# Second-layer matmuls of the Fourier MLP: middle tile moved from a split low-precision path to half-array fp32 matmuls, with PSUM banks for stages C and D laid out anew

A Trainium2 kernel in raw Bass, reviewed for correctness before it was run.

## The reference

~~~python
import numpy as np
import jax
import jax.numpy as jnp
def _softmax(x, axis=-1):
    return jax.nn.softmax(x, axis=axis)
def _gelu(x):
    return jax.nn.gelu(x, approximate=True)
def _silu(x):
    return jax.nn.silu(x)
def _sigmoid(x):
    return jax.nn.sigmoid(x)
def _layernorm(x, axis=-1, eps=1e-5):
    m = jnp.mean(x, axis=axis, keepdims=True)
    v = jnp.var(x, axis=axis, keepdims=True)
    return (x - m) / jnp.sqrt(v + eps)
def _scatter_add(tgt, idx, src, axis=0):
    return tgt.at[idx].add(src)
def _segment_sum(src, seg, n):
    return jax.ops.segment_sum(src, seg, n)
kernel_name = 'mk_conv_seq_d1_conv_nhwc768_1b4fcf'
def setup_inputs(seed: int = 0):
    np.random.seed(seed)
    _w = jnp.asarray
    def _rec_inputs():
        import jax
        import jax.numpy as jnp
        _gk = jax.random.key(seed)
        x = -4.65e-05 + 0.9999 * jax.random.normal(jax.random.fold_in(_gk, 1), (4, 128, 128, 768), jnp.float32)
        return x
    x = _rec_inputs()
    def _L0_conv_setup():
        import jax, jax.numpy as jnp
        import numpy as np
        HIDDEN = 768
        NUM_BLOCKS = 8
        BLOCK = HIDDEN // NUM_BLOCKS
        FACTOR = 1
        LAMBDA = 0.01
        SCALE = 0.02
        def _softshrink(v, lam):
            return jnp.sign(v) * jnp.maximum(jnp.abs(v) - lam, 0.0)
        key = jax.random.key(seed)
        k0, k1, k2, k3, k4 = jax.random.split(key, 5)
        B, H, W, C = (4, 128, 128, HIDDEN)
        x = jax.random.normal(k0, (B, H, W, C), dtype=jnp.float32)
        w1 = SCALE * jax.random.normal(k1, (2, NUM_BLOCKS, BLOCK, BLOCK * FACTOR), dtype=jnp.float32)
        b1 = SCALE * jax.random.normal(k2, (2, NUM_BLOCKS, BLOCK * FACTOR), dtype=jnp.float32)
        w2 = SCALE * jax.random.normal(k3, (2, NUM_BLOCKS, BLOCK * FACTOR, BLOCK), dtype=jnp.float32)
        b2 = SCALE * jax.random.normal(k4, (2, NUM_BLOCKS, BLOCK), dtype=jnp.float32)
        return {'x': x, 'w1': w1, 'b1': b1, 'w2': w2, 'b2': b2}
    _L0_conv_all = _L0_conv_setup()
    _L0_conv_in = {k: v for k, v in _L0_conv_all.items() if k in ('w1', 'b1', 'w2', 'b2', )}
    del _L0_conv_all
    return {
        "x": x,
        "L0_conv_w1": _L0_conv_in["w1"],
        "L0_conv_b1": _L0_conv_in["b1"],
        "L0_conv_w2": _L0_conv_in["w2"],
        "L0_conv_b2": _L0_conv_in["b2"],
    }
def reference(x, L0_conv_w1, L0_conv_b1, L0_conv_w2, L0_conv_b2):
    import jax
    import jax.numpy as jnp
    def _L0_conv_ref(x, w1, b1, w2, b2):
        import jax, jax.numpy as jnp
        import numpy as np
        HIDDEN = 768
        NUM_BLOCKS = 8
        BLOCK = HIDDEN // NUM_BLOCKS
        FACTOR = 1
        LAMBDA = 0.01
        SCALE = 0.02
        def _softshrink(v, lam):
            return jnp.sign(v) * jnp.maximum(jnp.abs(v) - lam, 0.0)
        bias = x
        dtype = x.dtype
        B, H, W, C = x.shape
        xf = jnp.fft.rfft2(x.astype(jnp.float32), axes=(1, 2), norm='ortho')
        xf = xf.reshape(B, H, W // 2 + 1, NUM_BLOCKS, BLOCK)
        xr, xi = (xf.real, xf.imag)
        o1r = jax.nn.relu(jnp.einsum('bhwni,nio->bhwno', xr, w1[0]) - jnp.einsum('bhwni,nio->bhwno', xi, w1[1]) + b1[0])
        o1i = jax.nn.relu(jnp.einsum('bhwni,nio->bhwno', xi, w1[0]) + jnp.einsum('bhwni,nio->bhwno', xr, w1[1]) + b1[1])
        o2r = jnp.einsum('bhwni,nio->bhwno', o1r, w2[0]) - jnp.einsum('bhwni,nio->bhwno', o1i, w2[1]) + b2[0]
        o2i = jnp.einsum('bhwni,nio->bhwno', o1i, w2[0]) + jnp.einsum('bhwni,nio->bhwno', o1r, w2[1]) + b2[1]
        o = jnp.stack([o2r, o2i], axis=-1)
        o = _softshrink(o, LAMBDA)
        xc = jax.lax.complex(o[..., 0], o[..., 1]).reshape(B, H, W // 2 + 1, C)
        out = jnp.fft.irfft2(xc, s=(H, W), axes=(1, 2), norm='ortho')
        return out.astype(dtype) + bias
    def _gn(v, G=32, eps=1e-5):
        B_, H_, W_, C_ = v.shape
        g = v.reshape(B_, H_, W_, G, C_ // G)
        m = jnp.mean(g, axis=(1, 2, 4), keepdims=True)
        s = jnp.var(g, axis=(1, 2, 4), keepdims=True)
        return ((g - m) / jnp.sqrt(s + eps)).reshape(v.shape)
    def _ln_c(v, eps=1e-6):
        m = jnp.mean(v, axis=-1, keepdims=True)
        s = jnp.var(v, axis=-1, keepdims=True)
        return (v - m) / jnp.sqrt(s + eps)
    def _ln_t(v, eps=1e-5):
        m = jnp.mean(v, axis=-1, keepdims=True)
        s = jnp.var(v, axis=-1, keepdims=True)
        return (v - m) / jnp.sqrt(s + eps)
    def _to_tokens(v):
        B_, H_, W_, C_ = v.shape
        return v.reshape(B_, H_ * W_, C_)
    def _from_tokens(t, like):
        return t.reshape(like.shape)
    x = _L0_conv_ref(x, L0_conv_w1, L0_conv_b1, L0_conv_w2, L0_conv_b2)
    return x
_drawn_inputs = setup_inputs
def setup_inputs(seed=0):
    import zlib
    import numpy as np
    out = dict(_drawn_inputs(seed))
    spreads = {}
    factors = {'L0_conv_b1': 8.0}
    for name, (base, spread) in spreads.items():
        noise = np.random.default_rng([zlib.crc32(name.encode()), seed]).standard_normal(out[name].shape)
        drawn = base * np.exp(spread * noise) if base else spread * noise
        out[name] = jnp.asarray(drawn.astype(out[name].dtype))
    for name, factor in factors.items():
        out[name] = (out[name] * factor).astype(out[name].dtype)
    return out
~~~

## The kernel before

This version passed the check below.

~~~python
from contextlib import ExitStack
import numpy as np
import concourse.bass as bass
from concourse import mybir
F32 = mybir.dt.float32
F32R = mybir.dt.float32r
ALU = mybir.AluOpType
ACT = mybir.ActivationFunctionType
IMAGES, SIZE, HIDDEN, BLOCKS = 4, 128, 768, 8
BLOCK = HIDDEN // BLOCKS
UNITS = IMAGES * BLOCKS
HALF = SIZE // 2
LAMBDA = 0.01
FW_EVEN, FW_ODD, FH, IH, FLIP_RE, FLIP_IM, IW_COS, IW_SIN = (slice(SIZE * i, SIZE * (i + 1)) for i in range(8))
STEPS = [(0, HALF)] + [(k, k + 1) for k in range(1, HALF - 1, 2)] + [(HALF - 1,)]
NS = len(STEPS)
A_SLOTS = 4
NA = SIZE // A_SLOTS
CHUNK = 4
NQ = BLOCK // CHUNK
RING = 3
LAG = RING - 1
F_SLOTS = [(0, HALF + 1), (HALF + 1, SIZE)]
FQ = len(F_SLOTS)
NF = NQ * FQ
PIECES = [(1, 16), (17, 32), (33, 48), (49, HALF - 1)]
ROWS = [[(0, 17), (112, 128)], [(17, 33), (96, 112)], [(33, 49), (80, 96)], [(49, 80)]]
NP = len(PIECES)
FOLD_ROWS = 8
NFOLD = 2 * NP
NROWS = sum(map(len, ROWS))
A_ORDER = [g for i in range(NA // 2) for g in (i, NA - 1 - i)]
SEGMENTS = [(0, 0, BLOCK, 0, 0), (0, BLOCK, SIZE, 1, 0), (1, 0, HALF, 1, SIZE - BLOCK), (1, HALF, SIZE, 0, 0),
            (2, 0, BLOCK - HALF, 0, HALF), (2, BLOCK - HALF, SIZE, 1, 0)]
W2_COLUMNS = [tile * 2 * BLOCK for tile, *_ in SEGMENTS]
NEGATED = [(BLOCK, SIZE, 0), (0, HALF, 2 * BLOCK), (BLOCK - HALF, HALF, 4 * BLOCK), (HALF, SIZE, 4 * BLOCK)]
def constants():
    k = np.arange(SIZE)
    cos = np.cos(2 * np.pi * np.outer(k, k) / SIZE)
    sin = np.sin(2 * np.pi * np.outer(k, k) / SIZE)
    kw = np.arange(1, HALF)
    even = np.zeros((SIZE, SIZE))
    even[:, 0], even[:, 1] = cos[:, 0], cos[:, HALF]
    even[:, 2::2], even[:, 3::2] = cos[:, kw], -sin[:, kw]
    odd = np.zeros((SIZE, SIZE))
    odd[:, 0:-2:2], odd[:, 1:-2:2] = sin[:, kw], cos[:, kw]
    odd[:, -2], odd[:, -1] = cos[:, 0], cos[:, HALF]
    fh = np.concatenate([cos[:HALF + 1], sin[HALF + 1:]])
    fh[[0, HALF]] /= 2
    ih = np.concatenate([cos[:, :HALF + 1], -sin[:, HALF + 1:]], axis=1)
    iw_cos, iw_sin = np.zeros((SIZE, SIZE)), np.zeros((SIZE, SIZE))
    iw_cos[-2], iw_cos[-1] = cos[0], cos[HALF]
    iw_sin[-2], iw_sin[-1] = -cos[0], -cos[HALF]
    iw_cos[0:-2:2], iw_cos[1:-2:2] = 2 * cos[kw], -2 * sin[kw]
    iw_sin[0:-2:2], iw_sin[1:-2:2] = -2 * sin[kw], -2 * cos[kw]
    flip = np.eye(SIZE)[(-k) % SIZE]
    scale = 1.0 / SIZE
    parts = [even * scale, odd * scale, fh, ih, (np.eye(SIZE) + flip) / 2, (np.eye(SIZE) - flip) / 2,
             iw_cos * scale, iw_sin * scale]
    return np.concatenate(parts, axis=1).astype(np.float32)
def fourier_mlp(nc, x, w1, b1, w2, b2, dft, out):
    with ExitStack() as ctx:
        def sb(name, shape, dtype=F32):
            return ctx.enter_context(nc.sbuf_tensor(name, shape, dtype))
        def sem(name):
            return ctx.enter_context(nc.semaphore(name))
        xs = [sb(f"x{i}", [SIZE, SIZE, BLOCK]) for i in range(2)]
        spectrum = sb("spectrum", [SIZE, SIZE * (SIZE + 2)])
        U = spectrum[:, :].rearrange("p (s j) -> p s j", j=SIZE + 2)
        columns = [sb(f"columns{i}", [BLOCK, 2, SIZE, 2]) for i in range(2)]
        mixed = [sb(f"mixed{i}", [SIZE, 2, 2 * BLOCK]) for i in range(2)]
        hidden = [sb(f"hidden{i}", [SIZE, 2, SIZE]) for i in range(2)]
        hidden_high, hidden_low = ([sb(f"hidden_{x}{i}", [SIZE, SIZE], F32R) for i in range(2)] for x in ("high", "low"))
        relu1 = [sb(f"relu1_{i}", [SIZE, SIZE]) for i in range(2)]
        excess = [sb(f"excess{i}", [SIZE, BLOCK, 4]) for i in range(2)]
        real_kw = sb("real_kw", [SIZE, BLOCK, 4])
        sums_high, sums_low = (sb(f"sums_{x}", [SIZE, RING, SIZE, CHUNK], F32R) for x in ("high", "low"))
        doubled = sb("doubled", [SIZE, FOLD_ROWS, BLOCK])
        mats = sb("mats", [SIZE, 6 * SIZE])
        iw_high, iw_low = (sb(f"iw_{x}", [SIZE, 2, SIZE], F32R) for x in ("high", "low"))
        w1t = [sb(f"w1t{i}", [BLOCK, 3 * BLOCK]) for i in range(2)]
        w2t = [sb(f"w2t{i}", [SIZE, 6 * BLOCK]) for i in range(2)]
        w2_high, w2_low = (sb(f"w2_{x}", [SIZE, 4 * BLOCK], F32R) for x in ("high", "low"))
        over = sb("over", [SIZE, 1])
        b1t = [sb(f"b1t{i}", [SIZE, 3]) for i in range(2)]
        LOW_ROW = 32
        b2t = [sb(f"b2t{i}", [LOW_ROW + 1, 2 * BLOCK]) for i in range(2)]
        b2_high = sb("b2_high", [LOW_ROW + 1, 2 * BLOCK], F32R)
        b2_parts = sb("b2_parts", [SIZE, 2 * BLOCK], F32R)
        picks = sb("picks", [SIZE, SIZE], F32R)
        psum = ctx.enter_context(nc.psum_tensor("psum", [SIZE, 8, 512], F32))
        def bank(i, p=SIZE, n=512):
            return psum[0:p, i, 0:n]
        E_BANKS, F_BANKS = 3, [0, 1, 7]
        F_LAST = {NF - 3: 4, NF - 2: 5, NF - 1: 0}
        AHEAD = 2
        def bank_a(at):
            return bank(2 + at if at < AHEAD else 4 + at % 4, BLOCK)
        def bank_b(s):
            return bank(s % 2, SIZE, 4 * BLOCK).rearrange("p (k y) -> p k y", k=2)
        def bank_c(s):
            outer = bank(2 + s % 2, SIZE, 2 * SIZE)
            return [outer[:, 0:SIZE], bank(6 + s % 2, SIZE, SIZE), outer[:, SIZE:]]
        def bank_d(s):
            return bank(4 + s % 2, SIZE, 4 * BLOCK)
        def parts_d(s, rows):
            return bank_d(s).rearrange("p (q c) -> p c q", c=BLOCK)[:, :, 0:rows]
        bank_flip = bank(6, SIZE, 2 * BLOCK).rearrange("p (k c) -> p k c", k=2)
        def bank_e(q):
            return bank(4 + q % E_BANKS).rearrange("p (c h) -> p h c", h=SIZE)
        def bank_f(q, j):
            lo, hi = F_SLOTS[j]
            k = q * FQ + j
            return bank(F_LAST.get(k, F_BANKS[k % len(F_BANKS)]), SIZE, (hi - lo) * CHUNK).rearrange("p (h c) -> p h c", c=CHUNK)
        x_loaded = [[sem(f"x_loaded{i}_{p}") for p in range(NP)] for i in range(2)]
        x_folded = [sem(f"x_folded{i}") for i in range(2)]
        x_stored = [sem(f"x_stored{i}") for i in range(2)]
        w_loaded = [sem(f"w_loaded{i}") for i in range(2)]
        W_LOADS = 1 + 3 * len(SEGMENTS) + 2
        mats_loaded, iw_loaded = sem("mats_loaded"), sem("iw_loaded")
        iw_split = sem("iw_split")
        padding_set = sem("padding_set")
        w_negated, w2_split = sem("w_negated"), sem("w2_split")
        high_done, relu1_done, low_done = sem("high_done"), sem("relu1_done"), sem("low_done")
        u_zeroed = sem("u_zeroed")
        gathered = sem("gathered")
        a_done, a_copied = sem("a_done"), sem("a_copied")
        b_done, b_copied = sem("b_done"), sem("b_copied")
        c_done, relu_done = sem("c_done"), sem("relu_done")
        d_done, excess_done, shrunk = sem("d_done"), sem("excess_done"), sem("shrunk")
        b2_split = sem("b2_split")
        flip_done, flip_copied = sem("flip_done"), sem("flip_copied")
        e_done, high_copied, low_copied = sem("e_done"), sem("high_copied"), sem("low_copied")
        f_done, f_added = sem("f_done"), sem("f_added")
        pool_steps, dve_sums = sem("pool_steps"), sem("dve_sums")
        unfold_even, unfolded = sem("unfold_even"), sem("unfolded")
        block = ctx.enter_context(nc.Block())
        PAIRS = UNITS // 2
        PER_IMAGE = BLOCKS // 2
        def channels(m, par):
            return bass.ds((m % PER_IMAGE) * (2 * BLOCK) + par * BLOCK, BLOCK)
        def pixels(t, m, par):
            return t[m // PER_IMAGE].rearrange("h w c -> w h c")[:, :, channels(m, par)]
        def mirrored(t, lo, hi):
            return t[:, SIZE - hi:SIZE - lo + 1, :][:, ::-1, :]
        def tiles(s):
            return 3 if len(STEPS[s]) == 2 else 2
        @block.sync
        def _(sp):
            def load_x(m, par):
                src = pixels(x, m, par)
                for p, rows in enumerate(ROWS):
                    for lo, hi in rows:
                        sp.dma_start(xs[par][:, lo:hi, :], src[:, lo:hi, :]).then_inc(x_loaded[par][p], 16)
            def load_w(m, par):
                blk = (m % PER_IMAGE) * 2 + par
                def put(dst, src):
                    sp.dma_start(dst, src).then_inc(w_loaded[par], 16)
                put(w1t[par][:, BLOCK:].rearrange("p (r o) -> p r o", r=2), w1[:, blk].rearrange("r i o -> i r o"))
                for (tile, lo, hi, r, c), col in zip(SEGMENTS, W2_COLUMNS):
                    rows = slice(c, c + hi - lo)
                    for half in range(2):
                        put(w2t[par][lo:hi, col + half * BLOCK:col + (half + 1) * BLOCK], w2[half ^ r, blk, rows])
                    with nc.allow_non_contiguous_dma(reason="a bias on each partition"):
                        put(b1t[par][lo:hi, tile:tile + 1], b1[r, blk, rows].unsqueeze(1))
                for row in (0, LOW_ROW):
                    put(b2t[par][row:row + 1, :].rearrange("p (r c) -> p r c", r=2), b2[:, blk].unsqueeze(0))
            def store(m, par):
                dst = pixels(out, m, par)
                for i, rows in enumerate(ROWS):
                    sp.wait_ge(unfolded, (m * 2 + par) * NP + (i + 1))
                    for lo, hi in rows:
                        sp.dma_start(dst[:, lo:hi, :], xs[par][:, lo:hi, :]).then_inc(x_stored[par], 16)
            sp.dma_start(mats[:, :], dft[:, 0:6 * SIZE]).then_inc(mats_loaded, 16)
            sp.dma_start(excess[0][:, :, :].rearrange("p a b -> p (a b)")[:, 0:2 * SIZE],
                         dft[:, 6 * SIZE:]).then_inc(iw_loaded, 16)
            load_x(0, 0)
            load_w(0, 0)
            load_x(0, 1)
            load_w(0, 1)
            with sp.Fori(0, PAIRS - 1) as m:
                for par in range(2):
                    store(m, par)
                    sp.wait_ge(x_stored[par], (m + 1) * (16 * NROWS))
                    load_x(m + 1, par)
                    load_w(m + 1, par)
            for par in range(2):
                store(PAIRS - 1, par)
            for par in range(2):
                sp.wait_ge(x_stored[par], PAIRS * 16 * NROWS)
        @block.gpsimd
        def _(pool):
            def fold(m, par):
                t = xs[par]
                steps = (m * 2 + par - 1) * (2 * NFOLD)
                for i in range(NFOLD):
                    lo, hi = i * FOLD_ROWS + 1, min((i + 1) * FOLD_ROWS, HALF - 1)
                    if i % 2 == 0:
                        pool.wait_ge(x_loaded[par][i // 2], (m + 1) * (16 * len(ROWS[i // 2])))
                    up, down, twice = t[:, lo:hi + 1, :], mirrored(t, lo, hi), doubled[:, 0:hi + 1 - lo]
                    if i > 0:
                        pool.wait_ge(x_folded[par], m * NFOLD + i)
                    pool.tensor_tensor(twice, down, down, ALU.add).then_inc(pool_steps, 1)
                    pool.tensor_tensor(up, up, down, ALU.add).then_inc(pool_steps, 1)
                    ends = t[:, 0:1] if i == 0 else t[:, HALF:HALF + 1]
                    if i in (0, NFOLD - 1):
                        pool.tensor_tensor(ends, ends, ends, ALU.add)
                    pool.wait_ge(pool_steps, steps + 2 * (i + 1))
                    pool.tensor_tensor(down, up, twice, ALU.subtract).then_inc(x_folded[par], 1)
            fold(0, 1)
            with pool.Fori(1, PAIRS) as m:
                for par in range(2):
                    pool.wait_ge(x_folded[1 - par], (m + par) * NFOLD)
                    fold(m, par)
        @block.scalar
        def _(act):
            def gather(s):
                dst, k = columns[s % 2], len(STEPS[s])
                if s == 0:
                    for r, j in enumerate((0, SIZE)):
                        last = act.activation(dst[:, :, :, r], U[0:BLOCK, :, j:j + 2].rearrange("p s k -> p k s"), ACT.Copy)
                else:
                    j = 2 * STEPS[s][0]
                    last = act.activation(dst[:, 0:k], U[0:BLOCK, :, j:j + 2 * k].rearrange("p s (k r) -> p k s r", r=2),
                                          ACT.Copy)
                last.then_inc(gathered, 1)
            with act.Fori(0, PAIRS) as m:
                for par in range(2):
                    n = m * 2 + par
                    for i, g in enumerate(A_ORDER):
                        act.wait_ge(a_done, n * NA + (i + 1))
                        src = bank_a(i).rearrange("p (s j) -> p s j", s=A_SLOTS)
                        lo = g * A_SLOTS
                        if lo < HALF:
                            last = act.activation(U[0:BLOCK, lo:lo + A_SLOTS, 0:SIZE], src, ACT.Copy)
                        elif lo == HALF:
                            act.activation(U[0:BLOCK, lo:lo + 1, 0:SIZE], src[:, 0:1], ACT.Copy)
                            last = act.activation(U[0:BLOCK, lo + 1:lo + A_SLOTS, 2:SIZE + 2], src[:, 1:], ACT.Copy)
                        else:
                            last = act.activation(U[0:BLOCK, lo:lo + A_SLOTS, 2:SIZE + 2], src, ACT.Copy)
                        last.then_inc(a_copied, 1)
                    act.wait_ge(u_zeroed, n + 2)
                    act.wait_ge(a_copied, n * NA + NA)
                    gather(0)
                    gather(1)
                    act.wait_ge(w_loaded[par], (m + 1) * W_LOADS * 16)
                    for s in range(NS + 2):
                        if s < NS:
                            k = len(STEPS[s])
                            act.wait_ge(b_done, n * NS + (s + 1))
                            act.activation(mixed[s % 2][:, 0:k], bank_b(s)[:, 0:k], ACT.Copy).then_inc(b_copied, 1)
                            if s + 2 < NS:
                                gather(s + 2)
                        if 1 <= s <= NS:
                            t = s - 1
                            act.wait_ge(c_done, n * NS + (t + 1))
                            act.activation(hidden_high[t % 2][:, :], bank_c(t)[1], ACT.Relu,
                                           bias=b1t[par][:, 1:2]).then_inc(high_done, 1)
                            for tile in range(0, tiles(t), 2):
                                last = act.activation(hidden[t % 2][:, tile // 2], bank_c(t)[tile], ACT.Relu,
                                                      bias=b1t[par][:, tile:tile + 1])
                            last.then_inc(relu_done, 1)
                        if s >= 2:
                            t = s - 2
                            rows = 2 * len(STEPS[t])
                            act.wait_ge(d_done, n * NS + (t + 1))
                            if t >= 2:
                                act.wait_ge(shrunk, n * NS + (t - 1))
                            act.activation(excess[t % 2][:, :, 0:rows], parts_d(t, rows), ACT.Relu,
                                           bias=over[:, 0:1]).then_inc(excess_done, 1)
                    act.wait_ge(flip_done, n + 1)
                    act.activation(U[:, 0:BLOCK, SIZE:].rearrange("p c k -> p k c"), bank_flip,
                                   ACT.Copy).then_inc(flip_copied, 1)
                    for q in range(NQ):
                        act.wait_ge(e_done, n * NQ + (q + 1))
                        act.activation(sums_high[:, q % RING], bank_e(q), ACT.Copy).then_inc(high_copied, 1)
        @block.vector
        def _(dve):
            for t in (w2_high, w2_low):
                dve.memset(t[HALF:SIZE, 0:2 * BLOCK].bitcast(F32), 0.0).then_inc(padding_set, 1)
                dve.memset(t[0:HALF, 2 * BLOCK:].bitcast(F32), 0.0).then_inc(padding_set, 1)
            dve.memset(over[:, :], -LAMBDA).then_inc(padding_set, 1)
            dve.memset(b2_parts[:, :].bitcast(F32), 0.0).then_inc(padding_set, 1)
            dve.memset(picks[:, :].bitcast(F32), 0.0).then_inc(padding_set, 1)
            dve.wait_ge(padding_set, 7)
            for row in (0, LOW_ROW):
                dve.memset(picks[row:row + 1, :].bitcast(F32), 1.0).then_inc(padding_set, 1)
            iw = excess[0][:, :, :].rearrange("p a b -> p (a b)")[:, 0:2 * SIZE].rearrange("p (a b) -> p a b", a=2)
            dve.wait_ge(iw_loaded, 16)
            dve.tensor_copy(iw_high[:, :, :], iw).then_inc(iw_split, 1)
            dve.wait_ge(iw_split, 1)
            dve.tensor_tensor(iw_low[:, :, :], iw, iw_high[:, :, :], ALU.subtract).then_inc(iw_split, 1)
            t = xs[0]
            for i, (lo, hi) in enumerate(PIECES):
                up, down = t[:, lo:hi + 1, :], mirrored(t, lo, hi)
                dve.wait_ge(x_loaded[0][i], 16 * len(ROWS[i]))
                dve.tensor_tensor(up, up, down, ALU.add).then_inc(dve_sums, 1)
                ends = t[:, 0:1] if i == 0 else t[:, HALF:HALF + 1]
                if i in (0, NP - 1):
                    dve.tensor_tensor(ends, ends, ends, ALU.add)
                dve.wait_ge(dve_sums, i + 1)
                dve.scalar_tensor_tensor(down, down, -2.0, up, op0=ALU.mult, op1=ALU.add).then_inc(x_folded[0], 2)
            dve.memset(U[0:BLOCK, HALF + 1:SIZE, 0:2], 0.0).then_inc(u_zeroed, 1)
            with dve.Fori(0, PAIRS) as m:
                for par in range(2):
                    n = m * 2 + par
                    x_unit = xs[par]
                    dve.memset(U[0:BLOCK, 0:HALF + 1, SIZE:SIZE + 2], 0.0).then_inc(u_zeroed, 1)
                    dve.wait_ge(w_loaded[par], (m + 1) * W_LOADS * 16)
                    w1_im = slice(0, BLOCK)
                    dve.tensor_scalar(w1t[par][:, w1_im], w1t[par][:, 2 * BLOCK:], -1.0, None,
                                      ALU.mult).then_inc(w_negated, 1)
                    for lo, hi, col in NEGATED:
                        part = w2t[par][lo:hi, col:col + BLOCK]
                        dve.tensor_scalar(part, part, -1.0, None, ALU.mult).then_inc(w_negated, 1)
                    dve.wait_ge(w_negated, (n + 1) * (1 + len(NEGATED)))
                    halves = [(slice(0, HALF), slice(0, 2 * BLOCK)), (slice(HALF, SIZE), slice(2 * BLOCK, 4 * BLOCK))]
                    for rows, cols in halves:
                        dve.tensor_copy(w2_high[rows, cols], w2t[par][rows, 2 * BLOCK:4 * BLOCK]).then_inc(w2_split, 1)
                    dve.tensor_copy(b2_parts[0:1, :], b2t[par][0:1, :]).then_inc(b2_split, 1)
                    dve.tensor_copy(b2_high[LOW_ROW:, :], b2t[par][LOW_ROW:, :]).then_inc(b2_split, 1)
                    dve.wait_ge(b2_split, n * 3 + 2)
                    dve.tensor_tensor(b2_parts[LOW_ROW:LOW_ROW + 1, :], b2t[par][LOW_ROW:, :], b2_high[LOW_ROW:, :],
                                      ALU.subtract).then_inc(b2_split, 1)
                    dve.wait_ge(w2_split, n * 4 + 2)
                    for rows, cols in halves:
                        dve.tensor_tensor(w2_low[rows, cols], w2t[par][rows, 2 * BLOCK:4 * BLOCK], w2_high[rows, cols],
                                          ALU.subtract).then_inc(w2_split, 1)
                    for s in range(NS + 1):
                        if s < NS:
                            dve.wait_ge(high_done, n * NS + (s + 1))
                            dve.tensor_scalar(relu1[s % 2][:, :], bank_c(s)[1], b1t[par][:, 1:2], 0.0,
                                              ALU.add, ALU.max).then_inc(relu1_done, 1)
                            dve.wait_ge(relu1_done, n * NS + (s + 1))
                            dve.tensor_tensor(hidden_low[s % 2][:, :], relu1[s % 2][:, :], hidden_high[s % 2][:, :],
                                              ALU.subtract).then_inc(low_done, 1)
                        if s > 0:
                            t, kws = s - 1, STEPS[s - 1]
                            rows = 2 * len(kws)
                            dve.wait_ge(excess_done, n * NS + (t + 1))
                            j = 2 * kws[0]
                            dst = real_kw[:, :, :] if t == 0 else U[:, 0:BLOCK, j:j + rows]
                            dve.scalar_tensor_tensor(dst, parts_d(t, rows), LAMBDA, excess[t % 2][:, :, 0:rows], op0=ALU.add,
                                                     op1=ALU.min).then_inc(shrunk, 1)
                    for q in range(NQ + LAG):
                        if q < NQ:
                            dve.wait_ge(high_copied, n * NQ + (q + 1))
                            dve.tensor_tensor(sums_low[:, q % RING], bank_e(q), sums_high[:, q % RING],
                                              ALU.subtract).then_inc(low_copied, 1)
                        if q >= LAG:
                            c = (q - LAG) * CHUNK
                            for j, (lo, hi) in enumerate(F_SLOTS):
                                dve.wait_ge(f_done, n * NF + ((q - LAG) * FQ + (j + 1)))
                                part = x_unit[:, lo:hi, c:c + CHUNK]
                                dve.scalar_tensor_tensor(part, part, 0.5, bank_f(q - LAG, j), op0=ALU.mult,
                                                         op1=ALU.add).then_inc(f_added, 1)
                    dve.wait_ge(f_added, n * NF + NF)
                    for i in range(NP + 1):
                        if i < NP:
                            lo, hi = PIECES[i]
                            dve.tensor_tensor(x_unit[:, lo:hi + 1, :], x_unit[:, lo:hi + 1, :], mirrored(x_unit, lo, hi),
                                              ALU.add).then_inc(unfold_even, 1)
                        if i > 0:
                            lo, hi = PIECES[i - 1]
                            dve.wait_ge(unfold_even, n * NP + i)
                            dve.scalar_tensor_tensor(mirrored(x_unit, lo, hi), mirrored(x_unit, lo, hi), -2.0,
                                                     x_unit[:, lo:hi + 1, :], op0=ALU.mult,
                                                     op1=ALU.add).then_inc(unfolded, 1)
        @block.tensor
        def _(pe):
            def mat(columns):
                return mats[:, columns]
            def stage_a(m, par, n, first, end):
                for at, g in list(enumerate(A_ORDER))[first:end]:
                    if at % (NA // NP) == 0:
                        pe.wait_ge(x_folded[par], m * NFOLD + 2 * (at // (NA // NP) + 1))
                    if at >= AHEAD + 4:
                        pe.wait_ge(a_copied, n * NA + (at - 3))
                    if at == 3:
                        pe.wait_ge(f_added, n * NF)
                    for i in range(A_SLOTS):
                        slot = g * A_SLOTS + i
                        last = pe.matmul(bank_a(at)[:, i * SIZE:(i + 1) * SIZE], xs[par][:, slot, :],
                                         mat(FW_EVEN if slot <= HALF else FW_ODD), start=True, stop=True)
                    last.then_inc(a_done, 1)
            def stage_b(par, n, s):
                if s == 0:
                    pe.wait_ge(w_negated, (n + 1) * (1 + len(NEGATED)))
                    pe.wait_ge(f_added, n * NF)
                if s >= 2:
                    pe.wait_ge(b_copied, n * NS + (s - 1))
                pe.wait_ge(gathered, n * NS + (s + 1))
                for k in range(len(STEPS[s])):
                    re, im = columns[s % 2][:, k, :, 0], columns[s % 2][:, k, :, 1]
                    pe.matmul(bank_b(s)[:, k], re, w1t[par][:, BLOCK:], start=True, stop=False)
                    last = pe.matmul(bank_b(s)[:, k], im, w1t[par][:, :2 * BLOCK], start=False, stop=True)
                last.then_inc(b_done, 1)
            def stage_c(n, s):
                pe.wait_ge(b_copied, n * NS + (s + 1))
                if s >= 2:
                    pe.wait_ge(relu_done, n * NS + (s - 1))
                    pe.wait_ge(relu1_done, n * NS + (s - 1))
                flat = mixed[s % 2][:, :, :].rearrange("p k y -> p (k y)")
                for tile in range(tiles(s)):
                    last = pe.matmul(bank_c(s)[tile], flat[:, tile * SIZE:(tile + 1) * SIZE], mat(FH),
                                     start=True, stop=True)
                last.then_inc(c_done, 1)
            def stage_d(par, n, s):
                if s == 0:
                    pe.wait_ge(w2_split, n * 4 + 4)
                    pe.wait_ge(b2_split, n * 3 + 3)
                pe.wait_ge(relu_done, n * NS + (s + 1))
                pe.wait_ge(low_done, n * NS + (s + 1))
                if s >= 2:
                    pe.wait_ge(shrunk, n * NS + (s - 1))
                one, both = 2 * BLOCK, len(STEPS[s]) * 2 * BLOCK
                h, high, low, w, sums_d = hidden[s % 2], hidden_high[s % 2], hidden_low[s % 2], w2t[par], bank_d(s)
                bias = b2_parts[:, :].unsqueeze(1).broadcast_to([SIZE, len(STEPS[s]), 2 * BLOCK])
                pe.matmul(sums_d[:, 0:both].rearrange("p (k o) -> p k o", o=2 * BLOCK), picks[:, :], bias, start=True, stop=False)
                pe.matmul(sums_d[:, 0:both], high[:, :], w2_high[:, 0:both], start=False, stop=False)
                pe.matmul(sums_d[:, 0:both], low[:, :], w2_high[:, 0:both], start=False, stop=False)
                pe.matmul(sums_d[:, 0:both], high[:, :], w2_low[:, 0:both], start=False, stop=False)
                last = pe.matmul(sums_d[:, 0:one], h[:, 0], w[:, 0:one], start=False, stop=both == one)
                if both > one:
                    last = pe.matmul(sums_d[:, one:both], h[:, 1], w[:, 2 * one:], start=False, stop=True)
                last.then_inc(d_done, 1)
            def flip(n):
                pe.wait_ge(shrunk, n * NS + 1)
                pe.matmul(bank_flip, mat(FLIP_RE), real_kw[:, :, 0::2].rearrange("p c k -> p k c"), start=True, stop=False)
                pe.matmul(bank_flip, mat(FLIP_IM), real_kw[:, :, 1::2].rearrange("p c k -> p k c"), start=False, stop=True).then_inc(flip_done, 1)
            def stage_e(n, q):
                if q == 0:
                    pe.wait_ge(shrunk, n * NS + NS)
                    pe.wait_ge(flip_copied, n + 1)
                for i in range(CHUNK):
                    last = pe.matmul(bank_e(q)[:, :, i], U[:, q * CHUNK + i, 2:], mat(IH), start=True, stop=True)
                last.then_inc(e_done, 1)
            def stage_f(n, q):
                pe.wait_ge(low_copied, n * NQ + (q + 1))
                for j, (lo, hi) in enumerate(F_SLOTS):
                    k = q * FQ + j
                    if k == NF - 1:
                        pe.wait_ge(f_added, n * NF + (NF - 5))
                    elif k >= len(F_BANKS) and k not in F_LAST:
                        pe.wait_ge(f_added, n * NF + (k - len(F_BANKS) + 1))
                    high, low = sums_high[:, q % RING, lo:hi], sums_low[:, q % RING, lo:hi]
                    pe.matmul(bank_f(q, j), iw_high[:, j], high, start=True, stop=False)
                    pe.matmul(bank_f(q, j), iw_high[:, j], low, start=False, stop=False)
                    pe.matmul(bank_f(q, j), iw_low[:, j], high, start=False, stop=True).then_inc(f_done, 1)
            pe.wait_ge(iw_split, 2)
            pe.wait_ge(mats_loaded, 16)
            pe.wait_ge(padding_set, 9)
            with pe.Fori(0, PAIRS) as m:
                for par in range(2):
                    n = m * 2 + par
                    stage_a(m, par, n, AHEAD * par, NA)
                    for s in range(NS + 2):
                        if s < NS:
                            stage_b(par, n, s)
                        if 1 <= s <= NS:
                            stage_c(n, s - 1)
                        if s >= 2:
                            stage_d(par, n, s - 2)
                    flip(n)
                    if par == 0:
                        stage_a(m, 1, n + 1, 0, AHEAD)
                    for q in range(NQ + LAG):
                        if q < NQ:
                            stage_e(n, q)
                        if q >= LAG:
                            stage_f(n, q - LAG)
INPUTS = ["x", "L0_conv_w1", "L0_conv_b1", "L0_conv_w2", "L0_conv_b2"]
def kernel(**inputs):
    import concourse.bacc as bacc
    from concourse.bass_utils import run_bass_kernel_spmd
    nc = bacc.Bacc("TRN2", target_bir_lowering=False, num_devices=1, dynamic_dma_scratch_size=1024)
    arrays = {name: np.ascontiguousarray(inputs[name]) for name in INPUTS}
    arrays["dft"] = constants()
    args = [nc.dram_tensor(name, a.shape, F32, kind="ExternalInput").ap() for name, a in arrays.items()]
    out = nc.dram_tensor("out", arrays["x"].shape, F32, kind="ExternalOutput").ap()
    fourier_mlp(nc, *args, out)
    result = run_bass_kernel_spmd(nc, [arrays], core_ids=[0])
    return result.results[0]["out"]
~~~

## The change

The middle hidden tile holds 64 channels of each of two frequencies. Instead of splitting it and its weights into high and low float32r parts with zero padding, the kernel keeps it in fp32 and multiplies each 64-partition half by its own weights. Each frequency gets its own PSUM bank, so the two half-array matmuls never share a bank. Stage C gives up its double buffering to free those banks, and ScalarE loses one activation per step while VectorE loses the splitting work.

~~~diff
--- before.py
+++ after.py
@@ -69,19 +69,17 @@
         U = spectrum[:, :].rearrange("p (s j) -> p s j", j=SIZE + 2)
         columns = [sb(f"columns{i}", [BLOCK, 2, SIZE, 2]) for i in range(2)]
         mixed = [sb(f"mixed{i}", [SIZE, 2, 2 * BLOCK]) for i in range(2)]
         hidden = [sb(f"hidden{i}", [SIZE, 2, SIZE]) for i in range(2)]
-        hidden_high, hidden_low = ([sb(f"hidden_{x}{i}", [SIZE, SIZE], F32R) for i in range(2)] for x in ("high", "low"))
-        relu1 = [sb(f"relu1_{i}", [SIZE, SIZE]) for i in range(2)]
+        middle = [sb(f"middle{i}", [SIZE, SIZE]) for i in range(2)]
         excess = [sb(f"excess{i}", [SIZE, BLOCK, 4]) for i in range(2)]
         real_kw = sb("real_kw", [SIZE, BLOCK, 4])
         sums_high, sums_low = (sb(f"sums_{x}", [SIZE, RING, SIZE, CHUNK], F32R) for x in ("high", "low"))
         doubled = sb("doubled", [SIZE, FOLD_ROWS, BLOCK])
         mats = sb("mats", [SIZE, 6 * SIZE])
         iw_high, iw_low = (sb(f"iw_{x}", [SIZE, 2, SIZE], F32R) for x in ("high", "low"))
         w1t = [sb(f"w1t{i}", [BLOCK, 3 * BLOCK]) for i in range(2)]
         w2t = [sb(f"w2t{i}", [SIZE, 6 * BLOCK]) for i in range(2)]
-        w2_high, w2_low = (sb(f"w2_{x}", [SIZE, 4 * BLOCK], F32R) for x in ("high", "low"))
         over = sb("over", [SIZE, 1])
         b1t = [sb(f"b1t{i}", [SIZE, 3]) for i in range(2)]
         LOW_ROW = 32
         b2t = [sb(f"b2t{i}", [LOW_ROW + 1, 2 * BLOCK]) for i in range(2)]
@@ -98,14 +96,15 @@
             return bank(2 + at if at < AHEAD else 4 + at % 4, BLOCK)
         def bank_b(s):
             return bank(s % 2, SIZE, 4 * BLOCK).rearrange("p (k y) -> p k y", k=2)
         def bank_c(s):
-            outer = bank(2 + s % 2, SIZE, 2 * SIZE)
-            return [outer[:, 0:SIZE], bank(6 + s % 2, SIZE, SIZE), outer[:, SIZE:]]
+            outer = bank(2, SIZE, 2 * SIZE)
+            return [outer[:, 0:SIZE], bank(3, SIZE, SIZE), outer[:, SIZE:]]
         def bank_d(s):
-            return bank(4 + s % 2, SIZE, 4 * BLOCK)
+            pair = psum[:, 4 + 2 * (s % 2):6 + 2 * (s % 2), :].rearrange("p k n -> p (k n)")
+            return pair.rearrange("p (q n) -> p q n", q=4)[:, :, 0:BLOCK]
         def parts_d(s, rows):
-            return bank_d(s).rearrange("p (q c) -> p c q", c=BLOCK)[:, :, 0:rows]
+            return bank_d(s).rearrange("p q c -> p c q")[:, :, 0:rows]
         bank_flip = bank(6, SIZE, 2 * BLOCK).rearrange("p (k c) -> p k c", k=2)
         def bank_e(q):
             return bank(4 + q % E_BANKS).rearrange("p (c h) -> p h c", h=SIZE)
         def bank_f(q, j):
@@ -119,10 +118,10 @@
         W_LOADS = 1 + 3 * len(SEGMENTS) + 2
         mats_loaded, iw_loaded = sem("mats_loaded"), sem("iw_loaded")
         iw_split = sem("iw_split")
         padding_set = sem("padding_set")
-        w_negated, w2_split = sem("w_negated"), sem("w2_split")
-        high_done, relu1_done, low_done = sem("high_done"), sem("relu1_done"), sem("low_done")
+        w_negated = sem("w_negated")
+        middle_done = sem("middle_done")
         u_zeroed = sem("u_zeroed")
         gathered = sem("gathered")
         a_done, a_copied = sem("a_done"), sem("a_copied")
         b_done, b_copied = sem("b_done"), sem("b_copied")
@@ -253,10 +252,8 @@
                                 gather(s + 2)
                         if 1 <= s <= NS:
                             t = s - 1
                             act.wait_ge(c_done, n * NS + (t + 1))
-                            act.activation(hidden_high[t % 2][:, :], bank_c(t)[1], ACT.Relu,
-                                           bias=b1t[par][:, 1:2]).then_inc(high_done, 1)
                             for tile in range(0, tiles(t), 2):
                                 last = act.activation(hidden[t % 2][:, tile // 2], bank_c(t)[tile], ACT.Relu,
                                                       bias=b1t[par][:, tile:tile + 1])
                             last.then_inc(relu_done, 1)
@@ -275,15 +272,12 @@
                         act.wait_ge(e_done, n * NQ + (q + 1))
                         act.activation(sums_high[:, q % RING], bank_e(q), ACT.Copy).then_inc(high_copied, 1)
         @block.vector
         def _(dve):
-            for t in (w2_high, w2_low):
-                dve.memset(t[HALF:SIZE, 0:2 * BLOCK].bitcast(F32), 0.0).then_inc(padding_set, 1)
-                dve.memset(t[0:HALF, 2 * BLOCK:].bitcast(F32), 0.0).then_inc(padding_set, 1)
             dve.memset(over[:, :], -LAMBDA).then_inc(padding_set, 1)
             dve.memset(b2_parts[:, :].bitcast(F32), 0.0).then_inc(padding_set, 1)
             dve.memset(picks[:, :].bitcast(F32), 0.0).then_inc(padding_set, 1)
-            dve.wait_ge(padding_set, 7)
+            dve.wait_ge(padding_set, 3)
             for row in (0, LOW_ROW):
                 dve.memset(picks[row:row + 1, :].bitcast(F32), 1.0).then_inc(padding_set, 1)
             iw = excess[0][:, :, :].rearrange("p a b -> p (a b)")[:, 0:2 * SIZE].rearrange("p (a b) -> p a b", a=2)
             dve.wait_ge(iw_loaded, 16)
@@ -312,29 +306,18 @@
                                       ALU.mult).then_inc(w_negated, 1)
                     for lo, hi, col in NEGATED:
                         part = w2t[par][lo:hi, col:col + BLOCK]
                         dve.tensor_scalar(part, part, -1.0, None, ALU.mult).then_inc(w_negated, 1)
-                    dve.wait_ge(w_negated, (n + 1) * (1 + len(NEGATED)))
-                    halves = [(slice(0, HALF), slice(0, 2 * BLOCK)), (slice(HALF, SIZE), slice(2 * BLOCK, 4 * BLOCK))]
-                    for rows, cols in halves:
-                        dve.tensor_copy(w2_high[rows, cols], w2t[par][rows, 2 * BLOCK:4 * BLOCK]).then_inc(w2_split, 1)
                     dve.tensor_copy(b2_parts[0:1, :], b2t[par][0:1, :]).then_inc(b2_split, 1)
                     dve.tensor_copy(b2_high[LOW_ROW:, :], b2t[par][LOW_ROW:, :]).then_inc(b2_split, 1)
                     dve.wait_ge(b2_split, n * 3 + 2)
                     dve.tensor_tensor(b2_parts[LOW_ROW:LOW_ROW + 1, :], b2t[par][LOW_ROW:, :], b2_high[LOW_ROW:, :],
                                       ALU.subtract).then_inc(b2_split, 1)
-                    dve.wait_ge(w2_split, n * 4 + 2)
-                    for rows, cols in halves:
-                        dve.tensor_tensor(w2_low[rows, cols], w2t[par][rows, 2 * BLOCK:4 * BLOCK], w2_high[rows, cols],
-                                          ALU.subtract).then_inc(w2_split, 1)
                     for s in range(NS + 1):
                         if s < NS:
-                            dve.wait_ge(high_done, n * NS + (s + 1))
-                            dve.tensor_scalar(relu1[s % 2][:, :], bank_c(s)[1], b1t[par][:, 1:2], 0.0,
-                                              ALU.add, ALU.max).then_inc(relu1_done, 1)
-                            dve.wait_ge(relu1_done, n * NS + (s + 1))
-                            dve.tensor_tensor(hidden_low[s % 2][:, :], relu1[s % 2][:, :], hidden_high[s % 2][:, :],
-                                              ALU.subtract).then_inc(low_done, 1)
+                            dve.wait_ge(c_done, n * NS + (s + 1))
+                            dve.tensor_scalar(middle[s % 2][:, :], bank_c(s)[1], b1t[par][:, 1:2], 0.0,
+                                              ALU.add, ALU.max).then_inc(middle_done, 1)
                         if s > 0:
                             t, kws = s - 1, STEPS[s - 1]
                             rows = 2 * len(kws)
                             dve.wait_ge(excess_done, n * NS + (t + 1))
@@ -396,37 +379,37 @@
                     last = pe.matmul(bank_b(s)[:, k], im, w1t[par][:, :2 * BLOCK], start=False, stop=True)
                 last.then_inc(b_done, 1)
             def stage_c(n, s):
                 pe.wait_ge(b_copied, n * NS + (s + 1))
-                if s >= 2:
-                    pe.wait_ge(relu_done, n * NS + (s - 1))
-                    pe.wait_ge(relu1_done, n * NS + (s - 1))
+                if s >= 1:
+                    pe.wait_ge(relu_done, n * NS + s)
+                    pe.wait_ge(middle_done, n * NS + s)
                 flat = mixed[s % 2][:, :, :].rearrange("p k y -> p (k y)")
                 for tile in range(tiles(s)):
                     last = pe.matmul(bank_c(s)[tile], flat[:, tile * SIZE:(tile + 1) * SIZE], mat(FH),
                                      start=True, stop=True)
                 last.then_inc(c_done, 1)
             def stage_d(par, n, s):
                 if s == 0:
-                    pe.wait_ge(w2_split, n * 4 + 4)
                     pe.wait_ge(b2_split, n * 3 + 3)
                 pe.wait_ge(relu_done, n * NS + (s + 1))
-                pe.wait_ge(low_done, n * NS + (s + 1))
+                pe.wait_ge(middle_done, n * NS + (s + 1))
                 if s >= 2:
                     pe.wait_ge(shrunk, n * NS + (s - 1))
-                one, both = 2 * BLOCK, len(STEPS[s]) * 2 * BLOCK
-                h, high, low, w, sums_d = hidden[s % 2], hidden_high[s % 2], hidden_low[s % 2], w2t[par], bank_d(s)
-                bias = b2_parts[:, :].unsqueeze(1).broadcast_to([SIZE, len(STEPS[s]), 2 * BLOCK])
-                pe.matmul(sums_d[:, 0:both].rearrange("p (k o) -> p k o", o=2 * BLOCK), picks[:, :], bias, start=True, stop=False)
-                pe.matmul(sums_d[:, 0:both], high[:, :], w2_high[:, 0:both], start=False, stop=False)
-                pe.matmul(sums_d[:, 0:both], low[:, :], w2_high[:, 0:both], start=False, stop=False)
-                pe.matmul(sums_d[:, 0:both], high[:, :], w2_low[:, 0:both], start=False, stop=False)
-                last = pe.matmul(sums_d[:, 0:one], h[:, 0], w[:, 0:one], start=False, stop=both == one)
-                if both > one:
-                    last = pe.matmul(sums_d[:, one:both], h[:, 1], w[:, 2 * one:], start=False, stop=True)
+                h, mid, w, kws = hidden[s % 2], middle[s % 2], w2t[par], range(len(STEPS[s]))
+                sums_d = [bank_d(s)[:, 2 * k:2 * k + 2] for k in kws]
+                outer = [w[:, 0:2 * BLOCK], w[:, 4 * BLOCK:]]
+                for k in kws:
+                    pe.matmul(sums_d[k], picks[:, :], b2_parts[:, :].rearrange("p (r c) -> p r c", r=2), start=True, stop=False)
+                for k in kws:
+                    pe.matmul(sums_d[k], h[:, k], outer[k].rearrange("p (r c) -> p r c", r=2), start=False, stop=False)
+                for k in kws:
+                    half = slice(k * HALF, (k + 1) * HALF)
+                    last = pe.matmul(sums_d[k], mid[half, :], w[half, 2 * BLOCK:4 * BLOCK].rearrange("p (r c) -> p r c", r=2),
+                                     start=False, stop=True)
                 last.then_inc(d_done, 1)
             def flip(n):
-                pe.wait_ge(shrunk, n * NS + 1)
+                pe.wait_ge(shrunk, n * NS + (NS - 1))
                 pe.matmul(bank_flip, mat(FLIP_RE), real_kw[:, :, 0::2].rearrange("p c k -> p k c"), start=True, stop=False)
                 pe.matmul(bank_flip, mat(FLIP_IM), real_kw[:, :, 1::2].rearrange("p c k -> p k c"), start=False, stop=True).then_inc(flip_done, 1)
             def stage_e(n, q):
                 if q == 0:
@@ -448,9 +431,9 @@
                     pe.matmul(bank_f(q, j), iw_high[:, j], low, start=False, stop=False)
                     pe.matmul(bank_f(q, j), iw_low[:, j], high, start=False, stop=True).then_inc(f_done, 1)
             pe.wait_ge(iw_split, 2)
             pe.wait_ge(mats_loaded, 16)
-            pe.wait_ge(padding_set, 9)
+            pe.wait_ge(padding_set, 5)
             with pe.Fori(0, PAIRS) as m:
                 for par in range(2):
                     n = m * 2 + par
                     stage_a(m, par, n, AHEAD * par, NA)
~~~

## The check

The check is the build for the chip, then a run in the instruction-level simulator with its race detector on. The run must end, and the outputs must be finite and agree with the reference within bounds. The ways it can end:

A. it passes
B. a data race: two accesses to the same memory (SBUF, PSUM or DRAM) that nothing orders, a PSUM bank conflict among them
C. a semaphore race: a wait that different increments can meet, or an increment or clear that is not ordered with a wait and can change what the wait sees
D. deadlock or hang: instructions wait on each other for ever, whether the build finds the cycle, the simulator stops, or the run times out
E. NaN or inf turns up in an output or on the way
F. wrong values: finite, but they differ from the reference by more than the check allows
G. a read of memory that was never written or still holds another tile's data, or an access out of bounds
H. the build refuses the kernel: no space, an operand or instruction that the hardware rules do not allow, or a check of the builder such as low-precision accumulation
I. the chip stops the program with an error

## The review, before the run

**PSUM banks 2 and 3 (stage C, now single).** PE writes, ACT reads bank 2 and DVE reads bank 3.
- Reuse is guarded by `pe.wait_ge(relu_done, n * NS + s)` and `pe.wait_ge(middle_done, n * NS + s)`, which mean step s-1 has been read by both engines.
- At s = 0 the earlier tenants are stage A groups 0 and 1. The `gathered` wait in stage B follows ACT's wait for all `a_copied`.
- The early `stage_a(m, 1, n + 1, 0, AHEAD)` writes banks 2 and 3 after `stage_d(32)`, which waited for 33 of both counters. Safe.

**Banks 4 to 7 (stage D).** Even steps use 4 and 5, odd steps use 6 and 7.
- The AP gives q offsets 0 and 256 in each bank, so `sums_d[k]` stays inside one bank (last column 351).
- PE waits for `shrunk` of step s-2. DVE's read follows ACT's through `excess_done`, so the two readers never meet.
- Steps 0 and 1 follow stage A, whose banks are all copied.

**Flip, E and F after D.** `bank_flip` is bank 6, last used by odd step 31.
- Its `shrunk` is increment 32, exactly the new `n * NS + (NS - 1)`. The old wait of 1 would have been wrong here.
- Step 32 lies in bank 4. `stage_e` waits for all 33 before writing bank 4, and this also covers F's first use of bank 7.

**Accumulation bits.** The Trainium skill's PSUM page says a starting matmul clears the bits of the whole bank. Each bank here has one start (bias), then `h`, then `mid`, so no group clears the other's.

**Row tiles.** `mid[0:64]` and `mid[64:128]` may overlap in the array, but they write different banks. Only the last matmul increments `d_done`. The skill's TensorE page says matmuls finish in program order, so one increment suffices.

**`middle[s % 2]`.** DVE writes it and PE `stage_d` reads it after `middle_done`.
- Before rewriting at s, DVE has waited in iteration s-1 for `excess_done` of step s-2, which follows `d_done`.
- Waiting on `c_done` instead of ACT's old signal therefore loses no needed order.
- `hidden` is guarded likewise by ACT's `d_done` wait.

**Deadlock.** `stage_c(s-1)` needs `relu_done` and `middle_done` of s-2.
- ACT reaches that in its iteration s-1, needing `b_done` of s-1 and `c_done` of s-2. Both were issued in PE's iteration s-1.
- DVE's iteration s-3 needs `excess_done` of s-4, from ACT's iteration s-2. No cycle.

**Counts.**
- `padding_set`: three memsets, then two, matching waits of 3 and 5.
- `middle_done`: 33 per unit.
- `w_negated`: five per unit. DVE's wait is gone, but PE still waits at stage B step 0 before any read of `w2t`.
- No use of a removed semaphore remains.

**Layout.** Tile 1 rows 0–63 are imaginary channels 32–95 of frequency k = 0. Rows 64–127 are real channels 0–63 of k = 1. `half` and columns `2*BLOCK:4*BLOCK` match, and `outer` picks tiles 0 and 2. The q order (k, then re/im) matches `parts_d`.

**Last step (one frequency).** The k = 1 part of `mixed` is stale but finite, and fills `middle` rows 64–127. `kws` has length 1, so only rows 0–63 are used. `parts_d` with rows = 2 reads bank 4 only, so nothing unwritten is read.

**Numerics and space.** The middle product is now plain fp32 like the outer tiles, so accuracy does not fall. SBUF use shrinks.

**Least trusted place.** The fp32 matmul with K = 64 starting at partition 64 depends on the builder deriving the row tile from the operands. Both operands start at 64, a legal tile row. A multi-bank PSUM read by ACT and DVE is also new here, and the skill's advanced-details page allows it.

Chances: A 87%, B 4%, C 1%, D 1%, E 1%, F 2%, G 1%, H 3%, I 0%.

Forecast: A.

## The result

The version passed the check. It also gave the right result on a Trainium2 chip.

## Why

Each buffer that lost a spare copy or moved to another bank has a wait that fits its new place. The check and the chip run agree with this.

**Stage C on single banks.** Banks 2 and 3 are now rewritten every step.
- The guard is `pe.wait_ge(relu_done, n * NS + s)` with `pe.wait_ge(middle_done, n * NS + s)` under `if s >= 1`. Both counters gain 33 per unit, so the value n*33+s means that step s-1 has been read by ScalarE from bank 2 and by VectorE from bank 3.
- Keeping the old `n * NS + (s - 1)` under `s >= 2` would have let PE overwrite step s-1 while it was being read.
- VectorE now waits on `c_done` directly, so its read may start together with ScalarE's. In the version before, it could already overlap ScalarE's reads of the outer tiles after `high_done`. `bank(3, SIZE, SIZE)` keeps the middle tile out of ScalarE's bank. With the middle tile in bank 2 the two reads could collide.

**Stage D on a pair of banks.** The new view has four quarters of 256 columns, of which 96 are used, so frequency k has one bank to itself.
- The layout matters for the accumulation bits. The loops issue the bias matmul for every k first, each with `start=True`.
- Had both frequencies shared a bank as before, the second start would have cleared the bits of the first. The `h` matmul of k = 0 would then have overwritten its bias. The Trainium skill's page on PSUM states that a starting matmul clears the bits of the whole 2 KiB bank in the quadrants it writes.
- The layout also keeps the two `mid[half, :]` matmuls, which sit on different row tiles, out of one bank. The same page reports collisions between row tiles there.
- Reuse two steps later is held by `pe.wait_ge(shrunk, n * NS + (s - 1))`. VectorE reads after `excess_done`, hence after ScalarE.

**Flip in bank 6.** Odd stage D steps now own banks 6 and 7, and step 31 is the last of them.
- `stage_d(32)` has only waited for `shrunk` up to step 30, so `flip` needs its own wait. `pe.wait_ge(shrunk, n * NS + (NS - 1))` asks for 32 increments, which is steps 0 to 31.
- The old wait of 1 would have left PE free to write bank 6 while step 31 was being read.

**`middle` reused after two steps.** Before VectorE writes `middle[s % 2]` at s >= 2, its preceding trip has waited for `excess_done` of step s-2. ScalarE gives that only after `d_done` of step s-2, so PE has finished with the buffer.

**Counts.** `padding_set` lost four increments and now reaches 3 and then 5, matching the new waits. Leaving PE's wait at 9 would have hung it before its loop. The VectorE wait on `w_negated` served the removed split. PE still waits for five per unit at stage B step 0, before it reads `w2t`.

**Values.** The half slices match the packing of tile 1: imaginary channels of the first frequency on partitions 0–63, real channels of the second on 64–127. In the one-frequency last step, partitions 64–127 hold stale but finite data, and `kws` of length 1 never reads them.

The slips named here were not run. The result does not show how far the accuracy moved, what the change did for speed, or whether the two half-array matmuls really overlapped.

## On a chip

A simulator pass leaves open whether half-array matmuls that may overlap in the array, and reads spanning two PSUM banks, behave on silicon as modelled; the skill's PSUM page reports errors or wrong sums when different row tiles write one bank and quadrant, which the code avoids with one bank per frequency. Here the reported run on a Trainium2 chip gave the right result.

## The review in hindsight

The forecast of A was right. The deciding step was following bank 6 through its new owners: the review found it "last used by odd step 31" and matched that to increment 32, "exactly the new `n * NS + (NS - 1)`". That wait had to change only because of the bank move.

The second deciding step was noting that stage C's guards now cover step s-1, with the first step of a unit closed separately through `gathered`, and the early `stage_a` through the waits of `stage_d(32)`.

The least trusted place, the K = 64 matmul starting at partition 64, was accepted by the build and right on the chip. One gap is small: the review listed ScalarE on bank 2 and VectorE on bank 3 but did not say that these reads may run at the same time, which is why the middle tile needs its own bank. They could already overlap in the version before, where the middle tile also had its own bank.

## What to carry to other kernels

When a change moves PSUM tenants or drops a double buffer, list every bank's users in order and recompute each wait from the last user of that bank, including waits in stages that the change seems not to touch. Give accumulation groups that are open together in the same quadrants, each with its own starting matmul, separate banks, because a starting matmul clears the bits of the whole bank in the quadrants it writes. When increments are removed, recount every wait on that semaphore; when a wait is removed, find the one that still orders the remaining reader.
